# A change to a kernel

A Trainium2 kernel in Tile. Each change is traced through the code before it is run; then its result is given, and at the end why.

## The reference

~~~python
import numpy as np
import jax
import jax.numpy as jnp
def _softmax(x, axis=-1):
    return jax.nn.softmax(x, axis=axis)
def _gelu(x):
    return jax.nn.gelu(x, approximate=True)
def _silu(x):
    return jax.nn.silu(x)
def _sigmoid(x):
    return jax.nn.sigmoid(x)
def _layernorm(x, axis=-1, eps=1e-05):
    m = jnp.mean(x, axis=axis, keepdims=True)
    v = jnp.var(x, axis=axis, keepdims=True)
    return (x - m) / jnp.sqrt(v + eps)
def _scatter_add(tgt, idx, src, axis=0):
    return tgt.at[idx].add(src)
def _segment_sum(src, seg, n):
    return jax.ops.segment_sum(src, seg, n)
kernel_name = 'mk_xattn_ffn_d1_seqx_r2_9b4629'
def setup_inputs(seed: int=0):
    np.random.seed(seed)
    _w = jnp.asarray
    def _rec_inputs():
        import jax
        import jax.numpy as jnp
        _rk = jax.random.key(seed)
        x = -0.000125 + 0.9999 * jax.random.normal(jax.random.fold_in(_rk, 1), (8, 1024, 512), jnp.float32)
        _lenS = 1024 - jax.random.randint(jax.random.fold_in(_rk, 7), (8,), 0, max(1, 1024 // 4) + 1, jnp.int32)
        _lenS2 = 64 - jax.random.randint(jax.random.fold_in(_rk, 8), (8,), 0, max(1, 64 // 4) + 1, jnp.int32)
        _ctx_768P = jax.random.normal(jax.random.fold_in(_rk, 11), (8, 16, 384), jnp.float32)
        _ctx_768c = jax.random.dirichlet(jax.random.fold_in(_rk, 511), 0.3 * jnp.ones((16,), jnp.float32), (8, 64))
        _ctx_768t = jnp.einsum('bsk,bkd->bsd', _ctx_768c, _ctx_768P)
        _ctx_768t = _ctx_768t * jax.lax.rsqrt(jnp.mean(jnp.square(_ctx_768t)) + 1e-12) * 0.953939
        ctx_768 = 0.00272024 + 0.999456 * (_ctx_768t + 0.3 * jax.random.normal(jax.random.fold_in(_rk, 611), (8, 64, 384), jnp.float32))
        return (x, ctx_768)
    x, ctx_768 = _rec_inputs()
    def _L0_xattn_setup():
        import jax, jax.numpy as jnp
        import numpy as np
        QUERY_DIM = 512
        CONTEXT_DIM = 384
        HEADS = 8
        DIM_HEAD = 64
        INNER = HEADS * DIM_HEAD
        key = jax.random.key(seed)
        ks = jax.random.split(key, 7)
        B, S, L = (8, 2048, 77)
        x = jax.random.normal(ks[0], (B, S, QUERY_DIM), dtype=jnp.float32)
        context = jax.random.normal(ks[1], (B, L, CONTEXT_DIM), dtype=jnp.float32)
        Wq = jax.random.normal(ks[2], (QUERY_DIM, INNER), dtype=jnp.float32) * QUERY_DIM ** (-0.5)
        Wk = jax.random.normal(ks[3], (CONTEXT_DIM, INNER), dtype=jnp.float32) * CONTEXT_DIM ** (-0.5)
        Wv = jax.random.normal(ks[4], (CONTEXT_DIM, INNER), dtype=jnp.float32) * CONTEXT_DIM ** (-0.5)
        Wo = jax.random.normal(ks[5], (INNER, QUERY_DIM), dtype=jnp.float32) * INNER ** (-0.5)
        bo = jax.random.normal(ks[6], (QUERY_DIM,), dtype=jnp.float32) * 0.01
        return {'x': x, 'context': context, 'Wq': Wq, 'Wk': Wk, 'Wv': Wv, 'Wo': Wo, 'bo': bo}
    _L0_xattn_all = _L0_xattn_setup()
    _L0_xattn_in = {k: v for k, v in _L0_xattn_all.items() if k in ('Wq', 'Wk', 'Wv', 'Wo', 'bo')}
    del _L0_xattn_all
    def _L0_ffn_setup():
        import jax, jax.numpy as jnp
        import numpy as np
        HIDDEN = 512
        INNER = 2048
        def _weight_quant(w):
            scale = 1.0 / jnp.clip(jnp.mean(jnp.abs(w)), 1e-05)
            wq = jnp.clip(jnp.round(w * scale), -1.0, 1.0) / scale
            return w + jax.lax.stop_gradient(wq - w)
        def _act_quant(x):
            scale = 127.0 / jnp.clip(jnp.max(jnp.abs(x), axis=-1, keepdims=True), 1e-05)
            xq = jnp.clip(jnp.round(x * scale), -128.0, 127.0) / scale
            return x + jax.lax.stop_gradient(xq - x)
        def _bitlinear(x, w):
            return jnp.einsum('bsi,oi->bso', _act_quant(x), _weight_quant(w))
        key = jax.random.key(seed)
        k0, k1, k2, k3 = jax.random.split(key, 4)
        x = jax.random.normal(k0, (4, 1024, HIDDEN), dtype=jnp.float32)
        w_gate = jax.random.normal(k1, (INNER, HIDDEN), dtype=jnp.float32) / np.sqrt(HIDDEN)
        w_up = jax.random.normal(k2, (INNER, HIDDEN), dtype=jnp.float32) / np.sqrt(HIDDEN)
        w_down = jax.random.normal(k3, (HIDDEN, INNER), dtype=jnp.float32) / np.sqrt(INNER)
        return {'x': x, 'w_gate': w_gate, 'w_up': w_up, 'w_down': w_down}
    _L0_ffn_all = _L0_ffn_setup()
    _L0_ffn_in = {k: v for k, v in _L0_ffn_all.items() if k in ('w_gate', 'w_up', 'w_down')}
    del _L0_ffn_all
    return {'x': x, 'ctx_768': ctx_768, 'L0_xattn_Wq': _L0_xattn_in['Wq'], 'L0_xattn_Wk': _L0_xattn_in['Wk'], 'L0_xattn_Wv': _L0_xattn_in['Wv'], 'L0_xattn_Wo': _L0_xattn_in['Wo'], 'L0_xattn_bo': _L0_xattn_in['bo'], 'L0_ffn_w_gate': _L0_ffn_in['w_gate'], 'L0_ffn_w_up': _L0_ffn_in['w_up'], 'L0_ffn_w_down': _L0_ffn_in['w_down']}
def reference(x, ctx_768, L0_xattn_Wq, L0_xattn_Wk, L0_xattn_Wv, L0_xattn_Wo, L0_xattn_bo, L0_ffn_w_gate, L0_ffn_w_up, L0_ffn_w_down):
    import jax
    import jax.numpy as jnp
    def _L0_xattn_ref(x, context, Wq, Wk, Wv, Wo, bo):
        import jax, jax.numpy as jnp
        import numpy as np
        QUERY_DIM = 512
        CONTEXT_DIM = 384
        HEADS = 8
        DIM_HEAD = 64
        INNER = HEADS * DIM_HEAD
        B, S, _ = x.shape
        L = context.shape[1]
        scale = DIM_HEAD ** (-0.5)
        q = (x @ Wq).reshape(B, S, HEADS, DIM_HEAD).transpose(0, 2, 1, 3)
        k = (context @ Wk).reshape(B, L, HEADS, DIM_HEAD).transpose(0, 2, 1, 3)
        v = (context @ Wv).reshape(B, L, HEADS, DIM_HEAD).transpose(0, 2, 1, 3)
        attn = jnp.einsum('bhsd,bhld->bhsl', q, k) * scale
        attn = jax.nn.softmax(attn, axis=-1)
        out = jnp.einsum('bhsl,bhld->bhsd', attn, v)
        out = out.transpose(0, 2, 1, 3).reshape(B, S, INNER)
        return out @ Wo + bo
    def _L0_ffn_ref(x, w_gate, w_up, w_down):
        import jax, jax.numpy as jnp
        import numpy as np
        HIDDEN = 512
        INNER = 2048
        def _weight_quant(w):
            scale = 1.0 / jnp.clip(jnp.mean(jnp.abs(w)), 1e-05)
            wq = jnp.clip(jnp.round(w * scale), -1.0, 1.0) / scale
            return w + jax.lax.stop_gradient(wq - w)
        def _act_quant(x):
            scale = 127.0 / jnp.clip(jnp.max(jnp.abs(x), axis=-1, keepdims=True), 1e-05)
            xq = jnp.clip(jnp.round(x * scale), -128.0, 127.0) / scale
            return x + jax.lax.stop_gradient(xq - x)
        def _bitlinear(x, w):
            return jnp.einsum('bsi,oi->bso', _act_quant(x), _weight_quant(w))
        gate = jax.nn.silu(_bitlinear(x, w_gate))
        up = _bitlinear(x, w_up)
        return _bitlinear(gate * up, w_down)
    x = x + _L0_xattn_ref(_layernorm(x, axis=-1), ctx_768, L0_xattn_Wq, L0_xattn_Wk, L0_xattn_Wv, L0_xattn_Wo, L0_xattn_bo)
    x = x + _L0_ffn_ref(_layernorm(x, axis=-1), L0_ffn_w_gate, L0_ffn_w_up, L0_ffn_w_down)
    return x
_drawn_inputs = setup_inputs
def setup_inputs(seed=0):
    import zlib
    import numpy as np
    out = dict(_drawn_inputs(seed))
    spreads = {}
    factors = {'L0_xattn_bo': 5.807}
    for name, (base, spread) in spreads.items():
        noise = np.random.default_rng([zlib.crc32(name.encode()), seed]).standard_normal(out[name].shape)
        drawn = base * np.exp(spread * noise) if base else spread * noise
        out[name] = jnp.asarray(drawn.astype(out[name].dtype))
    for name, factor in factors.items():
        out[name] = (out[name] * factor).astype(out[name].dtype)
    return out
~~~

## The kernel

This version passes the check below.

~~~python
from contextlib import ExitStack
import concourse.bass as bass
import concourse.tile as tile
from concourse import mybir
from concourse.bass import ts
from concourse.masks import make_identity
from concourse._compat import with_exitstack
F32 = mybir.dt.float32
BF16 = mybir.dt.bfloat16
U16 = mybir.dt.uint16
AF = mybir.ActivationFunctionType
ALU = mybir.AluOpType
AX = mybir.AxisListType
PSUM = bass.MemoryType.PSUM
ET = mybir.EngineType
ALL = {ET.PE, ET.Activation, ET.DVE, ET.Pool, ET.SP}
P = 128
HEADS = 8
EPS = 1e-5
CLIP = 1e-5
MAGIC = 12582912.0
@with_exitstack
def xattn_ffn_kernel(
    ctx: ExitStack,
    tc: tile.TileContext,
    x: bass.AP,
    context: bass.AP,
    w_q: bass.AP,
    w_k: bass.AP,
    w_v: bass.AP,
    w_o: bass.AP,
    b_o: bass.AP,
    w_gate: bass.AP,
    w_up: bass.AP,
    w_down: bass.AP,
    out: bass.AP,
):
    nc = tc.nc
    B, S, D = x.shape
    L, C = context.shape[1:]
    FF = w_gate.shape[0]
    ND = D // P
    NC = C // P
    NF = FF // P
    NS = FF // 512
    BL = B * L
    NT = S // P
    NQ = NT // 2
    NU = B * NT
    LEAD = 6
    HALF = FF // 2
    assert D == 512 and L * 2 == P and D == HEADS * 64 and BL == 512
    const = ctx.enter_context(tc.tile_pool(name="const", bufs=1))
    apool = ctx.enter_context(tc.tile_pool(name="apool", bufs=1))
    small = ctx.enter_context(tc.tile_pool(name="small", bufs=4))
    fpool = ctx.enter_context(tc.tile_pool(name="fpool", bufs=2))
    ps_m = ctx.enter_context(tc.tile_pool(name="ps_m", bufs=2, space=PSUM))
    ps_g = ctx.enter_context(tc.tile_pool(name="ps_g", bufs=6, space=PSUM))
    ctx.enter_context(tc.manual_schedule(engines=ALL))
    def product(name):
        return ps_m.tile([P, 512], F32, tag="mm", name=name)
    def bank(name):
        return ps_g.tile([P, 512], F32, tag="gu", name=name)
    def transposed(name):
        return bank(name).rearrange("p (n m) -> p n m", n=ND)
    ident = const.tile([P, P], F32, name="ident")
    make_identity(nc, ident)
    magic = const.tile([P, 1], F32, name="magic")
    nc.vector.memset(magic, MAGIC)
    neg_half = const.tile([P, 1], F32, name="neg_half")
    nc.gpsimd.memset(neg_half, -0.5)
    wq_t = const.tile([P, ND, D], F32, name="wq_t")
    wo_sb = const.tile([P, ND, D], F32, name="wo_sb")
    bo_sb = const.tile([P, D], F32, name="bo_sb")
    k_t = const.tile([P, ND, BL], F32, name="k_t")
    v_t = const.tile([P, ND, BL], F32, name="v_t")
    wg_t = const.tile([P, NF, ND, P], BF16, name="wg_t")
    arena = const.tile([P, 2 * ND * FF], BF16, name="arena")
    wu_t = arena[:, : ND * FF].rearrange("p (n c f) -> p n c f", n=NF, c=ND)
    wd_t = arena[:, ND * FF :].rearrange("p (f d) -> p f d", f=NF)
    score_rooms = [const.tile([P, ND, 512], F32, name=f"score_w_{i}") for i in range(3)]
    value_rooms = [const.tile([P, ND, D], F32, name=f"value_w_{i}") for i in range(3)]
    x_room = const.tile([P, 12 * D], F32, name="x_room")
    ones = x_room[:, 10 * D :][:, :P]
    nc.vector.memset(ones, 1.0)
    ln_room = const.tile([P, 4 * D], F32, name="ln_room")
    room = const.tile([P, 6 * D * 2], F32, name="room")
    h_rooms = [room[:, ts(i, 2 * D)] for i in range(3)]
    hq_rooms = [room[:, 6 * D + i * D :][:, :D].bitcast(BF16) for i in range(2)]
    hq_t_rooms = [
        room[:, 8 * D + 2 * i * D :][:, : 2 * D].bitcast(BF16).rearrange("p (f t) -> p f t", f=NF)
        for i in range(2)
    ]
    LATE = NU - 10
    late_xq_t = score_rooms[2].bitcast(BF16).rearrange("p c (i t) -> p (c i) t", t=P)
    late_dq = value_rooms[2][:, 0, :]
    last_hq_t = value_rooms[2][:, 2:4, :].bitcast(BF16).rearrange("p c (f t) -> p (c f) t", t=P)
    w_step = const.tile([P, 3], F32, name="w_step")
    w_scale = const.tile([P, 3], F32, name="w_scale")
    x_in = x.rearrange("b (p q r) d -> b q p r d", p=P, q=NQ)
    x_out = out.rearrange("b (p q r) d -> b q p r d", p=P, q=NQ)
    x_tiles = {}
    def load_x(pair):
        t = x_room[:, ts(pair % 6, 2 * D)].rearrange("p (r d) -> p r d", r=2)
        nc.sync.dma_start(out=t, in_=x_in[pair // NQ, pair % NQ])
        x_tiles[pair] = t
    def x_tile(i):
        return x_tiles[i // 2][:, i % 2, :]
    at = 0
    def early(*shape):
        nonlocal at
        n = 2 * shape[0] * shape[1]
        t = arena[:, at : at + n].bitcast(F32).rearrange("p (n d) -> p n d", n=shape[0])
        at += n
        return t
    wk_sb = early(NC, D)
    wv_sb = early(NC, D)
    ctx_t = early(NC, BL)
    ctx_sb = early(BL // P, C)
    wq_sb = early(ND, D)
    def transpose_context(c):
        held["context", c] = pt = transposed(f"ctx_tp_{c}")
        for n in range(BL // P):
            nc.tensor.transpose(pt[:, n, :], ctx_sb[:, n, ts(c, P)], ident)
    def copy_context(c):
        nc.vector.tensor_copy(ctx_t[:, c, :], held["context", c].rearrange("p n m -> p (n m)"))
    early_cols, late_cols = slice(0, 2 * L), slice(2 * L, BL)
    def project_context(w_sb, j, cols, name):
        pm = bank(f"{name}_{j}")[:, : cols.stop - cols.start]
        for c in range(NC):
            nc.tensor.matmul(
                pm, lhsT=w_sb[:, c, ts(j, P)], rhs=ctx_t[:, c, cols],
                start=(c == 0), stop=(c == NC - 1),
            )
        held[name, j] = pm
    def copy_projected(to, j, cols, name, copy):
        copy(to[:, j, cols], held[name, j])
    def transpose_wq(j):
        held["wq", j] = pt = transposed(f"wq_tp_{j}")
        for n in range(ND):
            nc.tensor.transpose(pt[:, n, :], wq_sb[:, n, ts(j, P)], ident)
    def centre_wq(j):
        row = held["wq", j].rearrange("p n m -> p (n m)")
        st = small.tile([P, 6], F32, tag="st", name=f"st_wq_{j}")
        nc.vector.bn_stats(st, row)
        mv = small.tile([P, 2], F32, tag="mv", name=f"mv_wq_{j}", bufs=8)
        nc.vector.bn_aggr(mv, st)
        nc.vector.tensor_scalar(wq_t[:, j, :], row, mv[:, 0:1], None, ALU.subtract)
    score_w, value_w = {}, {}
    held = {}
    def score_products(two, c):
        for b in (2 * two, 2 * two + 1):
            score_w[b] = score_rooms[b % 3]
        pm = [bank(f"score_ps_{two}_{c}_{h}") for h in range(2)]
        for j in range(ND):
            for h in range(2):
                rows = slice(64 * h, 64 * h + 64)
                nc.tensor.matmul(
                    pm[h][:, ts(j, P)], lhsT=wq_t[rows, j, ts(c, P)],
                    rhs=k_t[rows, j, ts(two, 2 * L)], start=True, stop=True,
                )
        held["score", c] = pm
    def score_copies(two, c, h, copy):
        frm = held["score", c][h].rearrange("p (j b l) -> p b j l", j=ND, b=2)
        for b in range(2):
            to = score_w[2 * two + b][:, c, :].rearrange("p (j h l) -> p h j l", j=ND, h=2)
            copy(to[:, h], frm[:, b])
    def value_products(two, j):
        for b in (2 * two, 2 * two + 1):
            value_w[b] = value_rooms[b % 3]
        pm = [bank(f"value_ps_{two}_{j}_{h}") for h in range(2)]
        for h in range(2):
            rows = slice(64 * h, 64 * h + 64)
            nc.tensor.matmul(
                pm[h], lhsT=v_t[rows, j, ts(two, 2 * L)], rhs=wo_sb[rows, j, :],
                start=True, stop=True,
            )
        held["value", j] = pm
    def value_copies(two, j, h, copy):
        for b in range(2):
            to = value_w[2 * two + b][64 * h : 64 * h + 64, j, :]
            frm = held["value", j][h][64 * b : 64 * b + 64, :]
            if j == 0 and h == 0:
                nc.vector.tensor_tensor(to, frm, bo_sb[64 * b : 64 * b + 64, :], ALU.add)
            else:
                copy(to, frm)
    def norm_stats(src, name, gain):
        mv = mean_var(src, name)
        return mv, inverse_std(mv, name, gain)
    def mean_var(src, name):
        st = small.tile([P, 6], F32, tag="st", name=f"st_{name}")
        nc.vector.bn_stats(st, src)
        mv = small.tile([P, 2], F32, tag="mv", name=f"mv_{name}", bufs=8)
        nc.vector.bn_aggr(mv, st)
        return mv
    def inverse_std(mv, name, gain):
        ve = small.tile([P, 1], F32, tag="ve", name=f"ve_{name}")
        nc.gpsimd.tensor_scalar(ve, mv[:, 1:2], EPS, gain, ALU.add, ALU.mult)
        rs = small.tile([P, 1], F32, tag="rs", name=f"rs_{name}", bufs=8)
        nc.gpsimd.tensor_tensor(rs, ve, neg_half, ALU.pow)
        return rs
    def act_scale(am, steps, name, dq=None):
        step = small.tile([P, 1], F32, tag="step", name=f"step_{name}")
        nc.vector.tensor_scalar(step, am, CLIP, 1.0 / 127.0, ALU.max, ALU.mult)
        scale = small.tile([P, 1], F32, tag="scale", name=f"scale_{name}")
        nc.vector.reciprocal(scale, step)
        if dq is None:
            dq = small.tile([P, 2], F32, tag="dq", name=f"dq_{name}")
        n = steps.shape[1]
        nc.vector.tensor_scalar(dq[:, :n], steps, step, None, ALU.mult)
        return scale, dq
    def split(src, name):
        halves = apool.tile([P, 2, D], U16, tag=f"{name[0]}2", name=f"split_{name}")
        nc.gpsimd.tensor_copy(halves, src.bitcast(U16).rearrange("p (d h) -> p h d", h=2))
        halves_t = apool.tile([P, 2 * ND, P], U16, tag=f"{name[0]}2_t", name=f"split_t_{name}")
        nc.sync.dma_start_transpose(out=halves_t, in_=halves.rearrange("p h d -> p (h d)"))
        return halves_t
    def join(copy, halves_t, name):
        whole = apool.tile([P, ND, P], F32, tag=f"{name[0]}_t", name=f"{name[0]}_t_{name}")
        copy(
            whole.rearrange("p c t -> p (c t)").bitcast(U16).rearrange("p (m h) -> p h m", h=2),
            halves_t.rearrange("p (h c) t -> p h (c t)", h=2),
        )
        return whole
    class Attention:
        def __init__(self, i):
            self.i, self.b, self.name = i, i // NT, f"a{i}"
        def transpose_x(self):
            self.x = x_tile(self.i)
            self.pt = transposed(f"x_tp_{self.name}")
            for c in range(ND):
                nc.tensor.transpose(self.pt[:, c, :], self.x[:, ts(c, P)], ident)
        def copy_x(self):
            self.x_t = apool.tile([P, ND, P], F32, tag="x_t", name=f"x_t_{self.name}")
            nc.scalar.copy(self.x_t, self.pt)
        def split_x(self):
            self.x = x_tile(self.i)
            self.x2_t = split(self.x, f"x_{self.name}")
        def join_x(self):
            self.x_t = join(nc.scalar.copy, self.x2_t, f"x_{self.name}")
        def split_p(self):
            self.p2_t = split(self.p.rearrange("p h l -> p (h l)"), f"p_{self.name}")
        def join_p(self):
            self.p_t = join(nc.gpsimd.tensor_copy, self.p2_t, f"p_{self.name}")
        def stats(self):
            _, self.rs = norm_stats(x_tile(self.i), self.name, 64.0)
        def scores(self, chunks):
            if chunks[0] == 0:
                self.pm = product(f"scores_{self.name}")
            for c in chunks:
                nc.tensor.matmul(
                    self.pm, lhsT=self.x_t[:, c, :], rhs=score_w[self.b][:, c, :],
                    start=(c == 0), stop=(c == ND - 1),
                )
        def softmax(self, between):
            self.less_maximum()
            self.exponentials()
            between()
            self.sums()
            self.probabilities()
        def less_maximum(self):
            pm = self.pm.rearrange("p (h l) -> p h l", h=HEADS)
            mx = small.tile([P, HEADS], F32, tag="mx", name=f"mx_{self.name}")
            nc.vector.tensor_reduce(mx, pm, AX.X, ALU.max)
            self.p = apool.tile([P, HEADS, L], F32, tag="p", name=f"p_{self.name}", bufs=2)
            nc.vector.tensor_tensor(
                self.p, pm, mx.unsqueeze(2).to_broadcast([P, HEADS, L]), ALU.subtract
            )
        def exponentials(self):
            nc.scalar.activation(self.p, self.p, AF.Exp, scale=self.rs)
        def sums(self):
            sm = small.tile([P, HEADS], F32, tag="sm", name=f"sm_{self.name}")
            nc.vector.tensor_reduce(sm, self.p, AX.X, ALU.add)
            self.rc = small.tile([P, HEADS], F32, tag="rc", name=f"rc_{self.name}")
            nc.vector.reciprocal(self.rc, sm)
        def probabilities(self):
            rc = self.rc.unsqueeze(2).to_broadcast([P, HEADS, L])
            nc.gpsimd.tensor_tensor(self.p, self.p, rc, ALU.mult)
        def transpose_p(self):
            self.pt = transposed(f"p_tp_{self.name}")
            p = self.p.rearrange("p h l -> p (h l)")
            for j in range(ND):
                nc.tensor.transpose(self.pt[:, j, :], p[:, ts(j, P)], ident)
        def copy_p(self):
            self.p_t = apool.tile([P, ND, P], F32, tag="p_t", name=f"p_t_{self.name}")
            nc.scalar.copy(self.p_t, self.pt)
        def output(self, chunks):
            if chunks[0] == 0:
                self.pm = product(f"attn_{self.name}")
            for j in chunks:
                nc.tensor.matmul(
                    self.pm, lhsT=self.p_t[:, j, :], rhs=value_w[self.b][:, j, :],
                    start=(j == 0), stop=(j == ND - 1),
                )
        def residual(self):
            nc.vector.tensor_tensor(self.x, self.pm, self.x, ALU.add)
    class FeedForward:
        def __init__(self, i):
            self.i, self.name = i, f"f{i}"
            self.last = i == NU - 1
        def stats(self):
            self.x = x_tile(self.i)
            self.mv, self.rs = norm_stats(self.x, self.name, 1.0)
        def normalise(self):
            self.ln = ln_room[:, ts(self.i % 2, D)]
            nc.vector.tensor_scalar(
                self.ln, self.x, self.mv[:, 0:1], self.rs, ALU.subtract, ALU.mult
            )
        def scale_x(self):
            am = small.tile([P, 1], F32, tag="am", name=f"am_x_{self.name}")
            nc.vector.tensor_reduce(am, self.ln, AX.X, ALU.max, apply_absolute_value=True)
            late = late_dq[:, ts(self.i % 8, 2)] if self.i >= LATE else None
            self.scale, self.dq = act_scale(am, w_step[:, 0:2], f"x_{self.name}", late)
        def quantise_x(self):
            self.round_x()
            self.shrink_x()
            self.turn_x()
        def round_x(self):
            nc.scalar.activation(self.ln, self.ln, AF.Identity, bias=magic, scale=self.scale)
        def shrink_x(self):
            self.xq = fpool.tile([P, D], BF16, tag="xq", name=f"xq_{self.name}", bufs=1)
            nc.gpsimd.tensor_scalar(self.xq, self.ln, -MAGIC, 1.0, ALU.add, ALU.mult)
        def turn_x(self):
            if self.i >= LATE:
                self.xq_t = late_xq_t[:, ts(self.i % 8, ND), :]
            else:
                self.xq_t = fpool.tile([P, ND, P], BF16, tag="xq_t", name=f"xq_t_{self.name}")
            nc.sync.dma_start_transpose(out=self.xq_t, in_=self.xq)
        def gate_up(self, s):
            if s == 0:
                self.h, self.ps = [], {}
                n = 4 if self.last else 2
                self.am = small.tile([P, n], F32, tag="am_h", name=f"am_h_{self.name}")
            if s % 2 == 0:
                self.h.append(h_rooms[(2 * self.i + s // 2) % 3])
            pg = bank(f"g_{self.name}_{s}")
            pu = bank(f"u_{self.name}_{s}")
            for ps, w_t in ((pg, wg_t), (pu, wu_t)):
                for c in range(ND):
                    nc.tensor.matmul(
                        ps, lhsT=self.xq_t[:, c, :], rhs=w_t[:, ts(s, 4), c, :],
                        start=(c == 0), stop=(c == ND - 1),
                    )
            self.ps[s] = pg, pu
        def intermediate(self, s):
            pg, pu = self.ps[s]
            h = self.h[s // 2]
            sg = ln_room[:, 2 * D + s % 2 * D :][:, :D]
            nc.scalar.activation(sg, pg, AF.Silu, scale=self.dq[:, 0:1])
            nc.vector.scalar_tensor_tensor(
                h[:, ts(s % 2, 512)], pu, self.dq[:, 1:2], sg, ALU.mult, ALU.mult
            )
            if self.last:
                part = h[:, ts(s % 2, 512)]
                nc.vector.tensor_reduce(
                    self.am[:, s : s + 1], part, AX.X, ALU.max, apply_absolute_value=True
                )
            elif s % 2 == 1:
                nc.vector.tensor_reduce(
                    self.am[:, s // 2 : s // 2 + 1], h, AX.X, ALU.max, apply_absolute_value=True
                )
        def scale_h(self):
            am = small.tile([P, 1], F32, tag="am", name=f"am_{self.name}")
            nc.vector.tensor_reduce(am, self.am, AX.X, ALU.max)
            self.scale, self.dq = act_scale(am, w_step[:, 2:3], f"h_{self.name}")
        def quantise_h(self):
            self.hq_t = hq_t_rooms[self.i % 2]
            for i in range(2):
                h = self.h[i]
                nc.scalar.activation(h, h, AF.Identity, bias=magic, scale=self.scale)
                hq = hq_rooms[i]
                nc.gpsimd.tensor_scalar(hq, h, -MAGIC, 1.0, ALU.add, ALU.mult)
                nc.sync.dma_start_transpose(out=self.hq_t[:, ts(i, NF // 2), :], in_=hq)
        def output(self):
            pm = product(f"down_{self.name}")
            for f in range(NF):
                nc.tensor.matmul(
                    pm, lhsT=self.hq_t[:, f, :], rhs=wd_t[:, f, :],
                    start=(f == 0), stop=(f == NF - 1),
                )
            nc.vector.scalar_tensor_tensor(
                self.x, pm, self.dq[:, 0:1], self.x, ALU.mult, ALU.add
            )
            pair = self.i // 2
            if self.i == NU - 2:
                nc.sync.dma_start(out=x_out[pair // NQ, pair % NQ][:, 0, :], in_=self.x)
            elif self.i % 2 == 1:
                nc.sync.dma_start(out=x_out[pair // NQ, pair % NQ], in_=x_tiles[pair])
        def quantise_h_last(self):
            self.hq_t = last_hq_t
            h = self.h[0]
            for q in range(2):
                nc.scalar.activation(
                    h[:, ts(q, 512)], h[:, ts(q, 512)], AF.Identity, bias=magic, scale=self.scale
                )
            nc.vector.tensor_scalar(self.h[1], self.h[1], self.scale, MAGIC, ALU.mult, ALU.add)
            nc.vector.tensor_scalar(hq_rooms[1], self.h[1], -MAGIC, 1.0, ALU.add, ALU.mult)
            for q in range(2):
                nc.gpsimd.tensor_scalar(
                    hq_rooms[0][:, ts(q, 512)], h[:, ts(q, 512)], -MAGIC, 1.0, ALU.add, ALU.mult
                )
            for i in (1, 0):
                nc.sync.dma_start_transpose(
                    out=self.hq_t[:, ts(i, NF // 2), :], in_=hq_rooms[i]
                )
        def output_last(self):
            pm = [product(f"down_{self.name}_{n}")[:, : D // 2] for n in range(2)]
            halves = list(range(NF // 2, NF)), list(range(NF // 2))
            for part in halves:
                for n in range(2):
                    for f in part:
                        nc.tensor.matmul(
                            pm[n], lhsT=self.hq_t[:, f, :], rhs=wd_t[:, f, ts(n, D // 2)],
                            start=(f == halves[0][0]), stop=(f == halves[1][-1]),
                        )
            pair = self.i // 2
            for n in range(2):
                x = self.x[:, ts(n, D // 2)]
                nc.vector.scalar_tensor_tensor(x, pm[n], self.dq[:, 0:1], x, ALU.mult, ALU.add)
                nc.sync.dma_start(
                    out=x_out[pair // NQ, pair % NQ][:, 1, ts(n, D // 2)], in_=x
                )
    weights = [(w_gate, wg_t), (w_up, wu_t), (w_down, wd_t)]
    chunks = {}
    spare = [room[:, ts(i, 2048)] for i in range(3)]
    spare += [t.rearrange("p c d -> p (c d)") for t in (score_rooms[2], value_rooms[2], wq_sb)]
    spare += [x_room[:, 6 * D : 10 * D], ln_room]
    places = {0: (0, 1, 2, 3), 1: (4, 5, 6, 7), 2: (0, 1, 3, 4)}
    def load_chunk(n):
        i, c = divmod(n, 4)
        w = weights[i][0]
        t = spare[places[i][c]]
        if i < 2:
            nc.sync.dma_start(
                out=t.rearrange("p (n d) -> p n d", d=D),
                in_=w[ts(c, 4 * P), :].rearrange("(n p) d -> p n d", p=P),
            )
        else:
            nc.sync.dma_start(out=t, in_=w[ts(c, P), :])
        chunks[i, c] = t
    sums = [small.tile([P, 4], F32, tag=f"wsum_{i}", name=f"wsum_{i}", bufs=1) for i in range(3)]
    unused = arena[:, 6 * NC * D :][:, :2048]
    def chunk_sum(n, on_scalar):
        i, c = divmod(n, 4)
        t, to = chunks[i, c], sums[i][:, c : c + 1]
        if on_scalar:
            nc.scalar.activation(unused, t, AF.Abs, accum_out=to)
        else:
            nc.vector.tensor_reduce(to, t, AX.X, ALU.add, apply_absolute_value=True)
    def weight_total(i):
        held["total", i] = small.tile([P, 1], F32, tag="wtot", name=f"wtot_{i}")
        nc.vector.tensor_reduce(held["total", i], sums[i], AX.X, ALU.add)
    def spread_total(i):
        held["mean", i] = pm = product(f"wtot_ps_{i}")
        nc.tensor.matmul(pm[:, 0:1], lhsT=ones, rhs=held["total", i], start=True, stop=True)
    def weight_scale(i):
        nc.vector.tensor_scalar(
            w_step[:, i : i + 1], held["mean", i][:, 0:1], 1.0 / (FF * D), CLIP, ALU.mult, ALU.max
        )
        nc.vector.reciprocal(w_scale[:, i : i + 1], w_step[:, i : i + 1])
    def part(n):
        return chunks[n // 8, n % 8 // 2][:, ts(n % 2, 1024)]
    def round_half(n, on_scalar):
        scale = w_scale[:, n // 8 : n // 8 + 1]
        if on_scalar:
            nc.scalar.activation(part(n), part(n), AF.Identity, bias=magic, scale=scale)
        else:
            nc.vector.tensor_scalar(part(n), part(n), scale, MAGIC, ALU.mult, ALU.add)
    def shrink_half(n):
        tag = ("x2", "p2", "x2_t", "p2_t")[n % 4]
        held["half", n] = wq = apool.tile([P, 2 * D], BF16, tag=tag, name=f"wq_{n}")
        nc.gpsimd.tensor_scalar(wq, part(n), -MAGIC, 1.0, ALU.add, ALU.mult)
    def clip_half(n):
        wq = held["half", n]
        nc.vector.tensor_scalar(wq, wq, -1.0, 1.0, ALU.max, ALU.min)
    def turn_half(n):
        i, c, g = n // 8, n % 8 // 2, n % 2
        w_t = weights[i][1]
        if i < 2:
            to = w_t[:, 4 * c + 2 * g :][:, :2].rearrange("p n c f -> p (n c) f")
        else:
            to = w_t[:, ts(g, 8), ts(c, P)]
        nc.sync.dma_start_transpose(out=to, in_=held["half", n])
    att = [Attention(i) for i in range(NU)]
    ffn = [FeedForward(i) for i in range(NU)]
    both = list(range(ND // 2)), list(range(ND // 2, ND))
    every = list(range(ND))
    first_loads = [
        (ctx_sb, context.rearrange("b l c -> (b l) c").rearrange("(n p) c -> p n c", p=P)),
        (wk_sb, w_k.rearrange("(n p) d -> p n d", p=P)),
        (wq_sb, w_q.rearrange("(n p) d -> p n d", p=P)),
        (wv_sb, w_v.rearrange("(n p) d -> p n d", p=P)),
        (wo_sb, w_o.rearrange("(n p) d -> p n d", p=P)),
        (bo_sb, b_o.unsqueeze(0).partition_broadcast(P).rearrange("p o d -> p (o d)")),
    ]
    copies = {"a": nc.scalar.copy, "v": nc.vector.tensor_copy}
    def ffn_stats(part):
        f = ffn[0]
        if part == "a":
            f.x = x_tile(0)
            f.mv = mean_var(f.x, f.name)
        elif part == "b":
            f.rs = inverse_std(f.mv, f.name, 1.0)
        elif part == "c":
            f.normalise()
            f.scale_x()
        else:
            {"d": f.round_x, "e": f.shrink_x, "f": f.turn_x}[part]()
    def keep(table, i, value):
        table[i] = value
    means = {}
    kinds = {
        "load": lambda n: nc.sync.dma_start(out=first_loads[n][0], in_=first_loads[n][1]),
        "load_x": load_x,
        "chunk": load_chunk,
        "context": transpose_context,
        "copy_context": copy_context,
        "wq": transpose_wq,
        "centre_wq": centre_wq,
        "k": lambda j: project_context(wk_sb, j, early_cols, "k"),
        "copy_k": lambda j, e: copy_projected(k_t, j, early_cols, "k", copies[e]),
        "v": lambda j: project_context(wv_sb, j, early_cols, "v"),
        "copy_v": lambda j, e: copy_projected(v_t, j, early_cols, "v", copies[e]),
        "k_late": lambda j: project_context(wk_sb, j, late_cols, "k_late"),
        "copy_k_late": lambda j, e: copy_projected(k_t, j, late_cols, "k_late", copies[e]),
        "v_late": lambda j: project_context(wv_sb, j, late_cols, "v_late"),
        "copy_v_late": lambda j, e: copy_projected(v_t, j, late_cols, "v_late", copies[e]),
        "score": lambda c: score_products(0, c),
        "score_copies": lambda c, e: score_copies(0, c, "va".index(e), copies[e]),
        "value": lambda j: value_products(0, j),
        "value_copies": lambda j, e: value_copies(0, j, "va".index(e), copies[e]),
        "mean_var": lambda i: keep(means, i, mean_var(x_tile(i), f"a{i}")),
        "inverse_std": lambda i: setattr(att[i], "rs", inverse_std(means[i], f"a{i}", 64.0)),
        "transpose_x": lambda i: att[i].transpose_x(),
        "copy_x": lambda i: att[i].copy_x(),
        "scores": lambda i: att[i].scores(every),
        "maximum": lambda i: att[i].less_maximum(),
        "exp": lambda i: att[i].exponentials(),
        "sums": lambda i: att[i].sums(),
        "probabilities": lambda i: att[i].probabilities(),
        "transpose_p": lambda i: att[i].transpose_p(),
        "copy_p": lambda i: att[i].copy_p(),
        "attend": lambda i: att[i].output(every),
        "residual": lambda i: att[i].residual(),
        "sum": lambda n, e: chunk_sum(n, e == "a"),
        "total": weight_total,
        "spread": spread_total,
        "scale": weight_scale,
        "round": lambda n, e: round_half(n, e == "a"),
        "shrink": shrink_half,
        "clip": clip_half,
        "turn": turn_half,
        "ffn": ffn_stats,
    }
    order = """
        load.0 load.1 load.2 load_x.0 load.3 chunk.0 chunk.1 chunk.2 chunk.3 load.4 load.5
        load_x.1 chunk.4 context.0 context.2 copy_context.0 context.1 copy_context.2
        copy_context.1 k.0 k.3 copy_k.0.a k.1 copy_k.3.a wq.2 copy_k.1.a wq.1 centre_wq.2 wq.0
        k.2 k_late.0 centre_wq.1 v_late.3 copy_k.2.v centre_wq.0 transpose_x.0 sum.0.a
        k_late.2 mean_var.1 copy_k_late.0.v inverse_std.1 mean_var.0 copy_x.0 v.3 sum.1.a
        inverse_std.0 wq.3 v_late.0 centre_wq.3 chunk.5 chunk.6 chunk.7 load_x.2
        copy_v_late.3.a copy_v.3.a sum.2.v score.0 copy_k_late.2.a copy_v_late.0.a score.1
        score_copies.0.a score_copies.0.v score.2 score_copies.1.a score_copies.1.v sum.3.a
        score.3 score_copies.2.v k_late.1 score_copies.3.v score_copies.2.a total.0
        score_copies.3.a spread.0 copy_k_late.1.a scale.0 scores.0 round.1.v round.0.a
        round.6.v round.5.a shrink.0 round.7.v round.4.v round.2.a shrink.1 transpose_x.1
        clip.0 v.0 maximum.0 copy_x.1 turn.0 shrink.2 value.3 sum.4.a clip.1 scores.1 chunk.8
        clip.2 turn.1 value_copies.3.v value_copies.3.a turn.2 mean_var.2 copy_v.0.a exp.0
        mean_var.3 inverse_std.2 value.0 sum.5.a maximum.1 inverse_std.3 transpose_x.2
        k_late.3 sums.0 value_copies.0.a value_copies.0.v probabilities.0 v_late.1 copy_x.2
        exp.1 mean_var.4 copy_k_late.3.a round.3.a sums.1 scores.2 inverse_std.4 mean_var.5
        sum.6.a shrink.3 copy_v_late.1.v sum.7.v shrink.4 chunk.9 sum.8.a transpose_x.3
        shrink.5 transpose_p.0 v.1 clip.3 clip.4 v.2 turn.3 shrink.6 copy_v.1.a total.1
        copy_p.0 clip.5 value.1 maximum.2 copy_v.2.a probabilities.1 copy_x.3 turn.5 spread.1
        value_copies.1.a value.2 inverse_std.5 value_copies.1.v turn.4 sum.9.a scores.3
        shrink.7 value_copies.2.v chunk.10 clip.6 value_copies.2.a scale.1 turn.6 round.10.v
        round.9.a attend.0 round.8.v round.12.a round.13.v shrink.8 round.15.v exp.2 shrink.9
        round.11.v sum.10.a transpose_x.4 residual.0 transpose_p.1 shrink.10 chunk.11 v_late.2
        sums.2 round.14.a clip.9 probabilities.2 clip.8 maximum.3 copy_x.4 turn.9 copy_p.1
        clip.7 turn.8 exp.3 attend.1 copy_v_late.2.v ffn.a turn.7 sum.11.a sums.3 clip.10
        probabilities.3 turn.10 total.2 transpose_p.2 residual.1 spread.2 shrink.11 copy_p.2
        scale.2 scores.4 round.17.v round.19.a shrink.12 clip.11 round.16.a turn.11 clip.12
        shrink.13 round.18.a turn.12 clip.13 shrink.14 attend.2 maximum.4 round.22.a turn.13
        shrink.15 clip.14 round.21.a turn.14 shrink.16 clip.15 round.23.a transpose_p.3
        residual.2 turn.15 ffn.b transpose_x.5 clip.16 copy_p.3 shrink.17 copy_x.5 turn.16
        ffn.c attend.3 exp.4 shrink.18 load_x.3 round.20.a clip.17 shrink.19 ffn.d clip.18
        turn.17 sums.4 ffn.e scores.5 clip.19 turn.18 probabilities.4 residual.3 mean_var.6
        shrink.20 turn.19 ffn.f clip.20 shrink.21 transpose_p.4 maximum.5 transpose_x.6
        copy_p.4 turn.20 shrink.22 copy_x.6 attend.4 clip.21 exp.5 shrink.23 clip.22 turn.21
        sums.5 inverse_std.6 turn.22 clip.23 probabilities.5 turn.23 residual.4
    """
    for entry in order.split():
        kind, n, *on = entry.split(".")
        kinds[kind](int(n) if n.isdigit() else n, *on)
    loaded = LEAD // 2 + 1
    def quantised(k):
        first = NU - 11
        if k < first:
            return [k + 1]
        if k < first + 3:
            return [first + 1 + 2 * (k - first), first + 2 + 2 * (k - first)]
        return [k + 4] if k + 4 < NU - 1 else []
    def downs(k):
        late = NU - 7
        if k < late:
            return [k - 1] if k > 0 else []
        return {late: [], NU - 1: [NU - 3, NU - 2], NU: [NU - 1]}.get(k, [k - 2])
    for k in range(NU + 1):
        f = ffn[k] if k < NU else None
        a = att[k + LEAD] if k + LEAD < NU else None
        prev = att[k + LEAD - 1] if k + LEAD - 1 < NU else None
        after = att[k + LEAD + 1] if k + LEAD + 1 < NU else None
        quant, extra = ([ffn[i] for i in quantised(k)] + [None, None])[:2]
        if not a:
            quant, extra = None, quant
        if k % 2 == 0 and loaded < NU // 2:
            load_x(loaded)
            loaded += 1
        if k > 0 and a:
            ffn[k - 1].quantise_h()
        if a:
            nc.scalar.preload_act_table(AF.Exp)
        if quant:
            quant.stats()
        if after:
            if k > 0:
                after.split_x()
            after.stats()
        if a:
            a.scores(every)
        def between():
            if k == 0:
                after.copy_x()
            nc.scalar.preload_act_table(AF.Silu)
            if quant:
                quant.normalise()
        if k == 0:
            prev.transpose_p()
            prev.copy_p()
            after.transpose_x()
        if a:
            a.softmax(between)
            a.split_p()
        if quant:
            quant.scale_x()
        if prev and a:
            prev.output(both[0])
        if f:
            f.gate_up(0)
            f.intermediate(0)
        if quant:
            quant.quantise_x()
        if after and k > 0:
            after.join_x()
        if prev and a:
            prev.output(both[1])
            prev.residual()
        if extra:
            extra.stats()
        if f:
            f.gate_up(1)
            f.intermediate(1)
            if not a:
                ffn[k - 1].quantise_h()
        if prev and not a:
            prev.output(every)
            prev.residual()
        if extra:
            extra.normalise()
        if k == NU - 5:
            ffn[NU - 1].normalise()
        if k == NU - 4:
            ffn[NU - 1].scale_x()
        if f:
            f.gate_up(2)
            f.intermediate(2)
        if extra:
            extra.scale_x()
        if f:
            f.gate_up(3)
            f.intermediate(3)
        if extra:
            extra.quantise_x()
        if k == NU - 4:
            ffn[NU - 1].quantise_x()
        if k == NU - 6:
            ffn[NU - 1].stats()
        if a:
            a.join_p()
        if f:
            f.scale_h()
            if f.last:
                f.quantise_h_last()
        if a:
            two, at = divmod(a.i, 2 * NT)
            if two + 1 < B // 2:
                if 8 <= at < 12:
                    score_products(two + 1, at - 8)
                    for h in range(2):
                        score_copies(two + 1, at - 8, h, nc.scalar.copy)
                elif 12 <= at:
                    value_products(two + 1, at - 12)
                    for h in range(2):
                        value_copies(two + 1, at - 12, h, nc.scalar.copy)
        for i in downs(k):
            if i == NU - 1:
                ffn[i].output_last()
            else:
                ffn[i].output()
_INS = [
    "x", "ctx_768", "L0_xattn_Wq", "L0_xattn_Wk", "L0_xattn_Wv", "L0_xattn_Wo", "L0_xattn_bo",
    "L0_ffn_w_gate", "L0_ffn_w_up", "L0_ffn_w_down",
]
_OUTS = [((8, 1024, 512), "float32")]
def kernel(**inputs):
    import numpy as _np
    import concourse.bacc as _bacc
    import concourse.tile as _tile
    from concourse import mybir as _mybir
    from concourse.bass_utils import run_bass_kernel_spmd as _run
    nc = _bacc.Bacc("TRN2", target_bir_lowering=False, num_devices=1)
    arrays, args = {}, []
    for name in _INS:
        a = _np.ascontiguousarray(inputs[name])
        arrays[f"in_{name}_dram"] = a
        args.append(nc.dram_tensor(f"in_{name}_dram", a.shape, _mybir.dt.from_np(a.dtype), kind="ExternalInput").ap())
    for i, (shape, dtype) in enumerate(_OUTS):
        dt = _mybir.dt.from_np(_np.dtype(dtype))
        args.append(nc.dram_tensor(f"out_{i}_dram", shape, dt, kind="ExternalOutput").ap())
    with _tile.TileContext(nc) as tc:
        xattn_ffn_kernel(tc, *args)
    r = _run(nc, [arrays], core_ids=[0])
    got = tuple(r.results[0][f"out_{i}_dram"] for i in range(len(_OUTS)))
    return got[0]
~~~

## The check

Each version is built for the chip and then run in the instruction-level simulator with its race detector on. The run must end, and the outputs must be finite and agree with the reference within bounds. A version can fail by a data race, a semaphore race, a deadlock, NaN or inf, wrong values, a read of memory that it has not written, or a refusal by the build. The simulator fills memory that was never written with NaN and refuses most reads of bytes that still belong to an earlier tile. Tile gives a tile its slot at its first write; tiles of one tag take their slots in the order in which the code first writes them, while other ready work may be reordered; a deadlock over slots is found when the kernel is built. The race detector takes semaphore waits and drains, with what follows from them, as order. Queue order serves between TensorE's matmuls and transposes, except in the row-tile case below; on another engine it does not order a compute instruction's write after an earlier compute instruction's read, whatever the distance. It also counts as data races, when nothing orders them, two engines on one PSUM bank and 32-partition quadrant, reads included; two matmuls from different row tiles of one tiling mode into one bank and quadrant; and two Pool instructions in which different Q7 cores both read or both write the same 16 partitions, the cores being counted from each operand's start partition. A wait on an engine's compute instruction covers its earlier compute instructions. Most reads of SBUF or PSUM bytes last written under another tensor's name are refused, padding included.

## Change 1, to the kernel above

~~~diff
--- before.py
+++ after.py
@@ -375,7 +375,7 @@
             pm = product(f"down_{self.name}")
             for f in range(NF):
                 nc.tensor.matmul(
-                    pm, lhsT=self.hq_t[:, f, :], rhs=wd_t[:, f, :],
+                    pm, lhsT=self.hq_t[:, f, :], rhs=wd8[:, f, :],
                     start=(f == 0), stop=(f == NF - 1),
                 )
             nc.vector.scalar_tensor_tensor(
@@ -593,6 +593,8 @@
         kind, n, *on = entry.split(".")
         kinds[kind](int(n) if n.isdigit() else n, *on)
     loaded = LEAD // 2 + 1
+    wd8 = score_rooms[2].rearrange("p a b -> p (a b)").bitcast(mybir.dt.float8e4).rearrange("p (f d) -> p f d", f=NF)
+    nc.vector.tensor_copy(wd8, wd_t, saturate=False)
     def quantised(k):
         first = NU - 11
         if k < first:
~~~

### Trace

1. Diff, hunk by hunk.
- Hunk 1: `FeedForward.output` takes its moving operand from `wd8[:, f, :]` instead of `wd_t[:, f, :]`. The `product` PSUM slot, the flags and `self.hq_t` are untouched. `output_last` keeps `wd_t`.
- Hunk 2: after the `order` walk, `wd8` becomes an fp8e4 view of `score_rooms[2]`. One VectorE `tensor_copy(wd8, wd_t, saturate=False)` fills it. No new tile, tag or explicit semaphore.

2. Is the view the right size? `score_rooms[2]` is `[P, ND, 512]` F32, so 4 x 512 x 4 = 8192 bytes per partition. As one-byte elements that is 8192 = 16 x 512, so `f=NF` gives `[P, 16, 512]`, the shape of `wd_t`. Row `f` occupies bytes 512f to 512f+511. No space is added.

3. Are operands and values legal? VectorE reads and writes SBUF, and a one-byte dtype may start anywhere. `clip_half` leaves `wd_t` at -1, 0 or 1, which fp8e4 holds exactly, so the conversion loses nothing. The matmul then has bf16 `lhsT` and fp8 `rhs`, both narrow. The Trainium skill does not forbid that pair, and does not say it is accepted either. The builder's handling of `saturate=False` is not printed. Both leave a small chance of a refusal.

4. Is `wd_t` complete when copied? `turn_half(n)` for n = 16..23 writes `w_t[:, ts(g, 8), ts(c, P)]`: c = 0..3 and g = 0,1 cover all 16 x 512 elements. The order string contains `turn.16` through `turn.23`, all before the new copy. These are transposing DMAs into `arena`, the tile that the copy reads, and Tile's tracking of accesses puts the copy behind them. No unwritten byte is read.

5. Is `score_rooms[2]` free at that moment? Its earlier occupant is `spare[3]`: chunk 3 by `places[0]`, then chunk 10 by `places[2]`. Chunk 10 is parts 20 and 21. Their last reads are `shrink.20` and `shrink.21`, both in the order string. Batches 0 and 1 use `score_rooms[0]` and `[1]`. The copy therefore lands on dead staging data, under the same tensor name.

6. Does the room stay untouched while `wd8` is live? `output` reads `wd8` for every `i` below NU-1 = 63, so `wd8` must last almost the whole loop. Writers of the room inside the loop: `score_products` sets `score_w[b] = score_rooms[b % 3]`, and `score_copies` writes `score_w[2 * two + b][:, c, :]`. It is called as `score_products(two + 1, at - 8)` for `8 <= at < 12`.

7. First trips.
- k = 0: `a.i` = 6, `at` = 6, so nothing is copied; `downs(0)` is empty.
- k = 1: `a.i` = 7, nothing is copied; `downs(1)` = [0]. Token tile 0 reads a good `wd8`.
- k = 2: `a.i` = 8, `divmod(8, 16)` = (0, 8). `score_products(1, 0)` sets `score_w[2] = score_rooms[2]` and `score_w[3] = score_rooms[0]`. `score_copies` for both h fills `score_rooms[2][:, 0, :]`, bytes 0..2047, which are `wd8` rows f = 0..3. Then `downs(2)` = [1] runs `ffn[1].output()` over those rows.

By k = 5 (c = 3) all 8192 bytes are fp32 score weights. Nothing restores `wd8`.

8. Does ordering hide it? The ScalarE write follows tile 0's matmul reads and precedes tile 1's, and Tile sees both through one tile, so they are synchronised. This is neither a race nor a stale-name read, since the write and the read use the same tensor; the data are simply the wrong bytes.

9. What do these bytes mean as fp8e4? The scores are fp32 sums over 64 products, so their low mantissa bytes are spread over all 256 codes. An fp8 format of this kind has NaN codes (0x7f and 0xff at least; more when the all-ones exponent is reserved). With 128 x 512 words in the first chunk, such codes occur hundreds of times or more. A NaN moving element makes its output column NaN for every stationary column, even against a zero in `hq_t`. `self.x` for tile 1 turns NaN and is stored to `out`.

10. Remaining places. Batch 2 attention reads `score_w[2]` after k = 5, so it sees real scores. Later b = 5 rewrites the room likewise, and `late_xq_t` stores bf16 bytes in it from i = LATE = 54. `output_last` still uses `wd_t` and is sound in itself.

11. Forecast: the overwrite at k = 2 is certain on every schedule. Random fp32 bytes read as fp8 should bring NaN or inf before any comparison of finite values. Finite wrong values rank second, a build refusal of the copy or the mixed matmul third.

Verdict before the run: it produces NaN or inf (chance of passing: 2 in 100).

### Result

The version produced NaN or inf.

~~~text
NonfiniteError: score_w_2_93 has 2424 nan elements, 3.69873046875%
~~~

## Trying a fix

Steps 7 and 9 found this. The name `score_w_2_93` is `score_rooms[2]`; 2424 at 3.69873046875% makes 65536 elements, which is 128 partitions times one 512-byte row of `wd8`. The repair needs 8192 bytes that no loop writer touches; the `wd_t` region has them.

~~~diff
--- before.py
+++ after.py
@@ -411,5 +411,5 @@
                     for f in part:
                         nc.tensor.matmul(
-                            pm[n], lhsT=self.hq_t[:, f, :], rhs=wd_t[:, f, ts(n, D // 2)],
+                            pm[n], lhsT=self.hq_t[:, f, :], rhs=wd8[:, f, ts(n, D // 2)],
                             start=(f == halves[0][0]), stop=(f == halves[1][-1]),
                         )
@@ -594,6 +594,11 @@
         kinds[kind](int(n) if n.isdigit() else n, *on)
     loaded = LEAD // 2 + 1
-    wd8 = score_rooms[2].rearrange("p a b -> p (a b)").bitcast(mybir.dt.float8e4).rearrange("p (f d) -> p f d", f=NF)
-    nc.vector.tensor_copy(wd8, wd_t, saturate=False)
+    stage = score_rooms[2].rearrange("p a b -> p (a b)")
+    nc.vector.tensor_copy(
+        stage.bitcast(mybir.dt.float8e4).rearrange("p (f d) -> p f d", f=NF), wd_t, saturate=False
+    )
+    wd_home = arena[:, ND * FF :][:, : ND * FF // 2]
+    nc.vector.tensor_copy(wd_home.bitcast(U16), stage.bitcast(U16))
+    wd8 = wd_home.bitcast(mybir.dt.float8e4).rearrange("p (f d) -> p f d", f=NF)
     def quantised(k):
         first = NU - 11
~~~

The fp8 bytes pass through `score_rooms[2]` before batch 2 needs it, then settle in the first 8192 bytes of the `wd_t` region, which nothing writes later. The U16 move keeps the bits and overlaps nothing. `output_last` must read `wd8` too, since `wd_t` is overwritten. No space is added. The values -1, 0 and 1 stay exact. What remains is the handling of the narrow views and the mixed matmul, which the failing run likely accepted already. Chance of passing: 88 in 100.

The patched version passed the check.

The pass confirms that the fp8 weights survive once they rest in the `wd_t` half of `arena`, and that the builder takes bf16 against fp8. It cures the fault and adds one VectorE copy. It gives up the bf16 weights: rows f = 0..7 of `wd_t` are overwritten, so `output_last` reads fp8 as well. That hunk was not tested alone, and the patched version was not run on a chip.

## Why change 1 failed

The deciding rule comes from the code: a view owns no bytes, so a later write through the room replaces the weights, however well the accesses are ordered.

Before the change `output` read `wd_t`, a part of `arena` that nothing wrote after `turn.23`, and the first `score_copies` into the room met only finished staging data.

A chip would be harmed too: the write and read follow in that order through one tile, so the matmul would take score bytes as weights (not run).

The trace in hindsight. Steps 6 and 7 decided it, and both hold: the room is reassigned to `score_w[2]` at k = 2, before `ffn[1].output()`.

Step 3 left open whether `saturate=False` and bf16 against fp8 would be refused; the patched version uses both and passed. Step 9 expected NaN codes "hundreds of times or more" in the first chunk; the count in the message is for an operand the size of one row of `wd8`, likely f = 0 of tile 1. That the NaN reaches `out` was not shown, since the message reports the operand. No second fault appeared.

To carry over. When a new long-lived operand is placed as a view in a reused buffer, list every later writer of that buffer, rotating assignments such as `b % 3` included, and compare the first such write with the operand's last read.
